# A change to a kernel

A Trainium2 kernel in Tile for eight cores. Each change is traced through the code before it is run; then its result is given, and at the end why.

## The inputs

From the reference program:

~~~python
kernel_name = 'mk_prb_d1_jaxref_r4_4adf6a'
~~~

The reference program's inputs, by name, type and shape, before any split over the cores:

~~~text
L0_attn_x: bfloat16 [1, 2048, 512]
L0_attn_x_q: bfloat16 [1, 1, 512]
L0_attn_x_k: bfloat16 [1, 1, 512]
L0_attn_x_v: bfloat16 [1, 1, 512]
L0_attn_Wq: bfloat16 [512, 512]
L0_attn_Wk: bfloat16 [512, 512]
L0_attn_Wv: bfloat16 [512, 512]
L0_attn_emb0: bfloat16 [1, 1, 512]
L0_attn_emb1: bfloat16 [1, 1, 512]
L0_ffn_Wr: bfloat16 [64, 512]
L0_ffn_router_bias: bfloat16 [64]
L0_ffn_affinity: bfloat16 [64, 4]
L0_ffn_te_W1: bfloat16 [256, 512]
L0_ffn_te_b1: bfloat16 [256]
L0_ffn_te_W2: bfloat16 [4, 256]
L0_ffn_te_b2: bfloat16 [4]
L0_ffn_Wg: bfloat16 [64, 512, 128]
L0_ffn_Wu: bfloat16 [64, 512, 128]
L0_ffn_Wd: bfloat16 [64, 128, 512]
L0_ffn_Sg: bfloat16 [2, 512, 512]
L0_ffn_Su: bfloat16 [2, 512, 512]
L0_ffn_Sd: bfloat16 [2, 512, 512]
~~~

## The kernel

This version passes the check below. Parts that the changes do not touch are left out, as marked.

~~~python
import numpy as np
import ml_dtypes
import concourse.bass as bass
from concourse import mybir
from concourse.kernels.custom_comms.mesh import (
    tile_mesh_allgather_device,
    tile_mesh_alltoall_device,
)
BF = mybir.dt.bfloat16
F32 = mybir.dt.float32
I32 = mybir.dt.int32
U32 = mybir.dt.uint32
ALU = mybir.AluOpType
# ... lines 14 to 20 stand in the diff
TH = 0.001
def input_shard_spec():
    return {"L0_attn_x": (None, ("core_a", "core_b", "hbm"), None)}
def kernel(tc, ins, outs):
    nc = tc.nc
    x = ins["L0_attn_x"]
# ... lines 27 to 31 left out
    neg = np.where(p_[None, :] >= p_[:, None], 0.0, -30000.0)
    parts_b = [
        ("ident", np.eye(128)), ("ones", np.ones((128, 128))),
        ("ustr", (p_[:, None] < p_[None, :]).astype(np.float64)), ("neg", neg),
# ... lines 36 to 38 left out
    parts_f = [
        ("b1c", rows((e_ // 8) * 64 * 128 + (e_ % 8) * 128)), ("iotahi", rows((np.arange(8)[:, None] * 64 + np.arange(NT)[None, :]).reshape(-1))), ("dconst", rows((7 - e_ % 8) * 128)),
        ("tl1", np.concatenate([p_[:, None] + 1 + 128 * i for i in range(2) for j in range(4)], 1)),
        ("src256", rows(np.arange(8) * 256)), ("iotx", rows(np.arange(NX))),
        ("ones", np.ones((128, 128))),
    ]
    def build(parts, dt):
# ... lines 46 to 49 left out
        return off, np.concatenate([a for _, a in parts], 1).astype(dt)
# ... lines 51 to 57 left out
    ret_d = nc.dram_tensor("ret_d", [8 * CAP, 512], BF)
    xn_all_d = ret_d[0:T, :]
    rcv_d = nc.dram_tensor("rcv_d", [8 * CAP + 128, 512], BF)
    from contextlib import ExitStack
    with ExitStack() as st:
        cst = st.enter_context(tc.tile_pool(name="cst", bufs=1))
        wk = st.enter_context(tc.tile_pool(name="wk", bufs=2))
        ps = st.enter_context(tc.tile_pool(name="ps", bufs=1, space=bass.MemoryType.PSUM))
        def ps1(tag, shape, dt=F32):
            return ps.tile(list(shape), dt, tag=tag, bufs=2 if tag in "Sg" else 1, name="ps" + tag)
        def psS(shape=(128, 512), dt=F32):
            return ps1("S", shape, dt)
        turn = [0]
        def psR(shape=(128, 512), dt=F32):
            turn[0] += 1
            return ps1("Sg"[turn[0] % 2], shape, dt)
        ET = mybir.EngineType
        with tc.manual_schedule():
            def after(dma, ev):
                tc.add_manual_dep(getattr(dma, "ins", dma), getattr(ev, "ins", ev).name, mybir.DependencyInfo(mybir.DependencyClass.Sync, mybir.DependencyReason.DATA), reason="keep the DMA rings short")
            cbt = cst.tile(list(cb.shape), BF, name="cbt")
            cft = cst.tile(list(cf.shape), F32, name="cft")
            B = lambda n: cbt[:, offb[n][0]:offb[n][0] + offb[n][1]]
# ... lines 81 to 93 left out
            def load_wn(c):
                return nc.sync.dma_start(out=wn[c][:], in_=ins["L0_attn_W" + c][:, :].rearrange("(o p) d -> p o d", p=128))
# ... lines 96 to 107 left out
            kbt = cst.tile([65, T], BF, name="kbt")
            qb = cst.tile([65, T], BF, name="qb")
# ... lines 110 to 115 left out
            identb = B("ident")
# ... lines 117 to 159 left out
                    nc.tensor.matmul(pm[:, k:k + 1], xn[:, i, k * 128:(k + 1) * 128], B("ones")[:, 0:1], start=(i == 0), stop=(i == 1))
# ... lines 161 to 182 left out
            Sd = cst.tile([128, 2, 4, 512], BF, name="Sd")
            def load_w(w, h):
                nmn = ("Wg", "Wu")[w]
                return nc.sync.dma_start(out=WgS[:, w, h * 4:h * 4 + 4].rearrange("p e k f -> p e (k f)"), in_=ins["L0_ffn_" + nmn][bass.ds(pid * 8 + h * 4, 4), :, :].rearrange("e (p k) f -> p e (k f)", k=4))
            def load_d(h):
                return nc.sync.dma_start(out=WdS[:, h * 4:h * 4 + 4], in_=ins["L0_ffn_Wd"][bass.ds(pid * 8 + h * 4, 4), :, :].rearrange("e f d -> f e d"))
            def load_s(tl, nmn, i):
                return nc.sync.dma_start(out=tl[:, i], in_=ins["L0_ffn_" + nmn][i].rearrange("(k p) d -> p k d", p=128))
            tile_mesh_allgather_device(tc, xn_all_d, xn_own_d[:, :], replica_groups=ALL)
            xnT = cst.tile([128, 4, 257], BF, name="xnT")
# ... lines 193 to 204 left out
            def mixadd(ci):
                nc.vector.tensor_add(inT[:, ci, :, :], inT[:, ci, :, :], xnT[:, :, 1:257])
            wT = {c: cst.tile([128, 4, 512], BF, name=f"wT{c}") for c in "qkv"}
            def wtrans(c):
                for h in range(2):
                    ptw = psR((128, 2, 512), BF)
                    for k in range(2):
                        for o in range(4):
                            nc.tensor.transpose(ptw[:, k, o * 128:(o + 1) * 128], wn[c][:, o, (2 * h + k) * 128:(2 * h + k + 1) * 128], identb)
                    nc.scalar.copy(wT[c][:, 2 * h:2 * h + 2, :], ptw[:])
            pr = ps1("o", [128, 3, 64])
            for k in range(4):
                nc.tensor.matmul(pr[:, 2, :], B("ones"), WrT[:, k, :], start=(k == 0), stop=(k == 3))
# ... lines 218 to 222 left out
            Lraw = cst.tile([128, 2, 64], F32, name="Lraw")
# ... lines 224 to 230 left out
            bc2 = lambda ap: ap.unsqueeze(1).to_broadcast([128, 2, 64])
# ... lines 232 to 264 left out
            dom = cst.tile([128, 64], F32, name="dom")
# ... lines 266 to 268 left out
            qks = cst.tile([128, 8, 256], BF, name="qks")
            qks4 = qks[:].rearrange("p (m two) t -> p two m t", two=2)
            def qk(ci, c, hs=None):
                for h in (range(2) if hs is None else hs):
                    pq = psR((128, 2, 256))
# ... lines 274 to 279 left out
            nc.vector.tensor_tensor(LB[:], LBr[:], bc2(dom[:]), op=ALU.add)
# ... lines 281 to 284 left out
            nc.vector.memset(v8[:, :, 4:8], 3.0e38)
            for i in range(2):
                nc.vector.match_replace(out=rep[:, i, :], in_to_replace=v8[:, i, :], in_values=LB[:, i, :], imm_value=-3.0e38)
            M = cst.tile([128, 2, 64], BF, name="M")
            nc.vector.tensor_tensor(M[:], LB[:], rep[:], op=ALU.is_gt)
            pk = ps1("y", [128, 3, 64])
            for i in range(2):
                nc.tensor.matmul(pk[:, 0, :], B("ones"), M[:, i, :], start=(i == 0), stop=(i == 1))
            cown = cst.tile([1, 64], BF, name="cown")
            nc.scalar.copy(cown[:], pk[0:1, 0, :])
            mixadd(0)
            embm = cst.tile([128, 512], F32, name="embm")
            base = cst.tile([128, 2, 512], F32, name="base")
            cnt = cst.tile([1, 8, 64], BF, name="cnt")
            tile_mesh_allgather_device(tc, cnt[:], cown[:], "R p e -> S p R e", replica_groups=ALL)
            nc.gpsimd.tensor_tensor(embm[:], emb[:, 0, :], emb[:, 1, :], op=ALU.add)
            nc.gpsimd.tensor_scalar(embm[:], embm[:], 0.5, None, op0=ALU.mult)
            for i in range(2):
                nc.gpsimd.tensor_tensor(base[:, i, :], embm[:], xo[:, i, :], op=ALU.add)
# ... lines 304 to 309 stand in the diff
            incf = inc[:].rearrange("p i e -> p (i e)")
            nc.vector.tensor_tensor_scan(incf, B("rm64"), Mf, 0.0, op0=ALU.mult, op1=ALU.add)
            rk = cst.tile([128, 3, 64], F32, name="rk")
            nc.vector.tensor_copy(rk[:], pk[:])
            nc.vector.tensor_mul(incf, incf, Mf)
            mixadd(1)
            for w in range(2):
# ... lines 317 to 323 stand in the diff
            tile_mesh_alltoall_device(tc, A[:], qks[:], "R p S t -> S p R t", replica_groups=ALL)
            loc = cst.tile([128, 64], F32, name="loc")
            nc.vector.tensor_tensor_scan(loc[:], B("rm8"), rk[:, 0, :], 0.0, op0=ALU.mult, op1=ALU.add)
            nc.vector.tensor_sub(loc[:], loc[:], rk[:, 0, :])
            Qp = cst.tile([128, 2, 64], F32, name="Qp")
            nc.vector.tensor_tensor(Qp[:], rk[:, 1:3, :], bc2(loc[:]), op=ALU.add)
            nc.vector.tensor_scalar(Qp[:], Qp[:], 511.0, -256.0, op0=ALU.min, op1=ALU.add)
            def pick(dst, src):
                for i in range(2):
                    for j in range(4):
                        junk = wk.tile([128, 64], F32, name="junk", bufs=4)
                        nc.vector.scalar_tensor_tensor(junk[:], inc[:, i, :], float(j + 1), src[:, i, :], op0=ALU.is_equal, op1=ALU.mult, accum_out=dst[:, i * 4 + j:i * 4 + j + 1])
            w8 = lambda n, dt=F32: cst.tile([128, 8], dt, name=n)
            nti = cst.tile([128, 2, 64], I32, name="nti")
            ev_cnt = nc.vector.tensor_scalar(nti[:, 0, :], pb[:, 1, :], 127.0, None, op0=ALU.add)
            after(load_s(Sg, "Sg", 0), ev_cnt)
# ... lines 340 to 342 left out
            gr = cst.tile([128, 2, 64], F32, name="gr")
            nc.vector.tensor_tensor(gr[:], rk[:, 1:3, :], bc2(pb[:, 0, :]), op=ALU.add)
            Xi = cst.tile([128, 64], F32, name="Xi")
            nc.vector.tensor_tensor_scan(Xi[:], B("rm8"), ntx[:], 0.0, op0=ALU.mult, op1=ALU.add)
            dd = cst.tile([128, 64], F32, name="dd")
            nc.vector.tensor_sub(dd[:], Xi[:], ntx[:])
# ... lines 349 to 360 stand in the diff
            nc.vector.tensor_copy(pji[:, 0, :], pj[:])
            nc.vector.tensor_scalar(pji[:, 1, :], pji[:, 0, :], 7, 511, op0=ALU.arith_shift_right, op1=ALU.bitwise_and)
            nc.vector.tensor_scalar(pji[:, 2, :], pji[:, 0, :], 127, None, op0=ALU.bitwise_and)
# ... lines 364 to 369 left out
            nc.vector.tensor_scalar(ovq[:], hl[:, 2, :], CAP - 256.0, 1.0e6, op0=ALU.is_ge, op1=ALU.mult)
            nc.vector.tensor_scalar(v1[:], hl[:, 2, :], 0.0, -2.0, op0=ALU.is_ge, op1=ALU.mult)
# ... lines 372 to 379 left out
            def shared_in(m):
                pg = psR((128, 2, 256))
                for w, tl in ((0, Sg), (1, Su)):
                    for k in range(4):
# ... lines 384 to 393 stand in the diff
            ptb = ps1("o", [128, 2, 8 * NT])
            b8 = lambda ap, n: ap.unsqueeze(2).to_broadcast([128, 8, n])
            nc.vector.tensor_tensor(oh0[:], B("iota128").unsqueeze(1).to_broadcast([128, 8, 128]), b8(hb[:, 1, :], 128), op=ALU.is_equal)
            for c in range(8):
                nc.scalar.activation(oh[:, 0, c, :], oh0[:, c, :], ACTF.Copy, scale=v1[:, c:c + 1])
            for c in range(8):
                nc.vector.tensor_scalar(hoh[:, c, :], C("iotahi"), hl[:, 0, c:c + 1], None, op0=ALU.is_equal)
            nc.vector.tensor_tensor(oh[:, 1], oh0[:], b8(hb[:, 3, :], 128), op=ALU.mult)
            Xo = cst.tile([128, 8, 8], F32, name="Xo")
            nc.vector.tensor_tensor(Xo[:], Xi[:].rearrange("p (c e) -> p e c", c=8), ownm[:, 0:8].unsqueeze(1).to_broadcast([128, 8, 8]), op=ALU.mult)
            Xow = w8("Xow")
            nc.vector.tensor_reduce(out=Xow[:], in_=Xo[:], axis=AX.X, op=ALU.add)
            tec = cst.tile([128, NX, 8], F32, name="tec")
            nc.vector.tensor_tensor(tec[:], C("iotx").unsqueeze(2).to_broadcast([128, NX, 8]), Xow[:].unsqueeze(1).to_broadcast([128, NX, 8]), op=ALU.is_ge)
            shared_in(0)
            for w in range(2):
                for c in range(8):
# ... lines 411 to 424 stand in the diff
            so, s1, s2, ab = wn_("so"), wn_("s1"), wn_("s2"), wn_("ab")
            nc.vector.tensor_reduce(out=so[:], in_=nz[:].rearrange("p r n -> p n r"), axis=AX.X, op=ALU.add)
            nc.vector.tensor_reduce(out=s1[:], in_=rt[:, :, 0, :].rearrange("p r n -> p n r"), axis=AX.X, op=ALU.add)
            nc.vector.scalar_tensor_tensor(ab[:], s1[:], -1.0, s1[:], op0=ALU.mult, op1=ALU.max)
# ... lines 429 to 434 stand in the diff
            for i in range(2):
                pv_ = psR()
                for k in range(4):
                    nc.tensor.matmul(pv_[:], inT[:, 2, k, i * 128:(i + 1) * 128], wT["v"][:, k, :], start=(k == 0), stop=(k == 3))
# ... lines 439 to 452 stand in the diff
                if s == 7:
# ... lines 454 to 463 stand in the diff
            nc.vector.tensor_scalar(neg_[:], s1[:], 0.0, 256.0, op0=ALU.is_lt, op1=ALU.mult)
            nc.vector.tensor_add(s2[:], s2[:], neg_[:])
            pad_ = wn_("pad_")
            nc.vector.tensor_scalar(pad_[:], s1[:], 0.0, 100000.0, op0=ALU.is_equal, op1=ALU.mult)
            nc.vector.tensor_add(sidx[:], s2[:], pad_[:])
            fst = {}
            def fT(s0, eng):
                pair = (s0, s0 + 1)
                ptx = ps1("t", [128, 2, 4, 128], BF)
                for b, s in enumerate(pair):
                    xgk = xgs[s][:].rearrange("s (p k) -> s k p", k=4)
                    for k in range(4):
                        nc.tensor.transpose(ptx[:, b, k, :], xgk[:, k, :], identb)
                xgT = wk.tile([128, 2, 4, 128], BF, name="xgT", bufs=2)
                eng(xgT[:, 0], ptx[:, 0])
                nc.scalar.copy(xgT[:, 1], ptx[:, 1])
                fst[s0] = xgT
            def fG(s0):
                pair = (s0, s0 + 1)
                xgT = fst[s0]
                pg = ps1("g", [128, 2, 2, 128])
                wdv = {}
                for b, s in enumerate(pair):
                    if s < 8:
                        wgv = lambda w, k: WgS[:, w, s, k, :]
                        wdv[s] = WdS[:, s, :]
                    else:
                        ev = xev[s - 8]
                        wgv = lambda w, k: WgS[:, w, bass.ds(ev, 1), k, :].rearrange("p a f -> p (a f)")
                        wdv[s] = WdS[:, bass.ds(ev, 1), :].rearrange("p a d -> p (a d)")
                    for w in range(2):
                        for k in range(4):
                            nc.tensor.matmul(pg[:, w, b, :], wgv(w, k), xgT[:, b, k, :], start=(k == 0), stop=(k == 3))
                th = wk.tile([128, 2, 128], F32, name="the", bufs=3)
                nc.scalar.activation(th[:], pg[:, 0], ACTF.Tanh, scale=0.5)
                fst[s0] = (pg, th, wdv)
            def fH(s0):
                pg, th, wdv = fst[s0]
                nc.vector.scalar_tensor_tensor(th[:], th[:], 1.0, pg[:, 0], op0=ALU.add, op1=ALU.mult)
                hT = wk.tile([128, 2, 128], BF, name="hT", bufs=3)
                nc.vector.tensor_tensor(hT[:], th[:], pg[:, 1], op=ALU.mult)
                fst[s0] = (hT, wdv)
            def fY(s0, eng):
                pair = (s0, s0 + 1)
                hT, wdv = fst[s0]
                py = ps1("y", [128, 2, 512])
                ye = wk.tile([128, 2, 512], BF, name="ye", bufs=3)
                for b, s in enumerate(pair):
                    nc.tensor.matmul(py[:, b, :], hT[:, b, :], wdv[s], start=True, stop=True)
                for b, s in enumerate(pair):
                    (nc.scalar.copy if b else eng)(ye[:, b, :], py[:, b, :])
                fst[s0] = ye
            def fS(s0):
                ye = fst[s0]
                for b, s in enumerate((s0, s0 + 1)):
                    ins_ = nc.gpsimd.indirect_dma_start(out=ret_d[:, :], out_offset=bass.IndirectOffsetOnAxis(ap=sidx[:, s:s + 1], axis=0), in_=ye[:, b, :], in_offset=None, bounds_check=8 * CAP - 1, oob_is_err=False)
                    ins_ = getattr(ins_, "ins", ins_)
                    if s:
                        tc.declare_no_dep(ins_, group="ret", reason="the slots of different tiles return to different rows")
                    tc.add_to_no_dep_group("ret", ins_)
            qt = qb[:].rearrange("p (g b i q) -> p g b i q", g=2, b=4, i=2)
            atts = [cst.tile([128, 8, 64], BF, name=f"att{i}") for i in range(2)]
            def score(i, g, jt):
# ... lines 527 to 533 stand in the diff
                Pt = wk.tile([128, 512], BF, name="Pt", bufs=5)
                nc.scalar.activation(Pt[:, 0:w], pS[:, 0:w], ACTF.Exp, scale=4.0)
                return Pt, b0 * 128, w
            def value(i, g, jt, po, sc):
                Pt, lo, w = sc
                nc.tensor.matmul(po[:, lo:512], va[:, jt, :], Pt[:, 0:w], start=(jt == 0), stop=(jt == 8 * g + 6 + i))
            def norm_a(po):
                oT = wk.tile([65, 512], BF, name="oT")
                nc.vector.tensor_copy(oT[:], po[:])
                return oT
            def norm_b(i, g, oT):
                pot = psS((128, 4, 66), BF)
                for b in range(4):
                    nc.tensor.transpose(pot[:, b, 0:65], oT[:, b * 128:(b + 1) * 128], identb[0:65, 0:65])
                rd = wk.tile([128, 4], F32, name="rd")
                nc.vector.reciprocal(rd[:], pot[:, :, 64])
                nc.vector.tensor_scalar(rd[:], rd[:], 0.5, None, op0=ALU.mult)
                for b in range(4):
                    nc.vector.scalar_tensor_tensor(atts[i][:, g * 4 + b, :], pot[:, b, 0:64], rd[:, b:b + 1], dE[:], op0=ALU.mult, op1=ALU.mult)
            def attention(i):
                pend, tail = [], []
                for _ in range(1):
                    for g in range(2):
                        po = ps1("o", [65, 512])
                        for jt in range(8 * g + 7 + i):
                            pend.append((i, g, jt, po, score(i, g, jt)))
                            if len(pend) > 3:
                                v = pend.pop(0)
                                value(*v)
                                if tail and v[2] >= 1:
                                    norm_b(*tail.pop())
                                if v[2] == 8 * v[1] + 6 + v[0]:
                                    tail.append((v[0], v[1], norm_a(v[3])))
                            yield
                while pend:
                    v = pend.pop(0)
                    value(*v)
                if tail:
                    norm_b(*tail.pop())
                norm_b(i, 1, norm_a(po))
                yield
            units = [attention(i) for i in range(2)]
            def att_(n, i=0):
                for _ in range(n):
# ... lines 578 to 583 stand in the diff
                nc.vector.tensor_tensor(hsT[:, m:m + 2, :], hsT[:, m:m + 2, :], shu[:, m:m + 2, 1, :], op=ALU.mult)
            fT(0, A_)
            nc.vector.tensor_copy(qb[0:64, :], bits[0:64, :])
            fG(0)
            fT(2, A_)
            fH(0)
            nc.vector.tensor_copy(kbt[0:64, :], bits[64:128, :])
            dE = cst.tile([128, 64], F32, name="dE")
            nc.vector.tensor_tensor(dE[:], embh[:, 1, :], embh[:, 0, :], op=ALU.subtract)
            am = cst.tile([128, 6], F32, name="am")
            def bits_max(q):
                nc.vector.tensor_reduce(out=am[:, 2 + q:3 + q], in_=bits[:, q * 512:(q + 1) * 512], axis=AX.X, op=ALU.max, apply_absolute_value=True)
            hm = cst.tile([128, 2, 8], I32, name="hm")
            ovf = w8("ovf")
            def ovf_bits():
                nc.vector.tensor_scalar(hm[:, 0, :], pji[:, 1, :], 63, None, op0=ALU.bitwise_and)
                nc.vector.tensor_scalar(hm[:, 1, :], pji[:, 1, :], 6, None, op0=ALU.arith_shift_right)
                nc.vector.tensor_scalar(ovf[:], hm[:, 0, :], float(NT), None, op0=ALU.is_ge)
                nc.vector.tensor_tensor(ovf[:], ovf[:], ovq[:], op=ALU.max)
                nc.vector.tensor_scalar(ovf[:], ovf[:], 1.0, None, op0=ALU.min)
# ... lines 604 to 608 left out
            def weights_a():
                nc.vector.tensor_tensor(L[:], Lraw[:], bc2(dom[:]), op=ALU.add)
                nc.vector.tensor_reduce(out=nmx[:, :, 0], in_=L[:], axis=AX.X, op=ALU.max, negate=True)
# ... lines 612 to 628 stand in the diff
            def weights_c():
                nc.vector.scalar_tensor_tensor(nmx[:, :, 3], nmx[:, :, 1], 1e-8, nmx[:, :, 2], op0=ALU.mult, op1=ALU.add)
                nc.vector.reciprocal(nmx[:, :, 3], nmx[:, :, 3])
                nc.vector.tensor_scalar(nmx[:, :, 3], nmx[:, :, 3], 0.5, None, op0=ALU.mult)
                nc.vector.scalar_tensor_tensor(rrow[:], hm[:, 1, :], float(CAP), hl[:, 2, :], op0=ALU.mult, op1=ALU.add)
                nc.vector.tensor_scalar(rrow[:], rrow[:], 256.0, None, op0=ALU.add)
                nc.vector.tensor_scalar(nov[:], ovf[:], -1.0, 1.0, op0=ALU.mult, op1=ALU.add)
                for i in range(2):
                    nc.vector.scalar_tensor_tensor(wj[:, i * 4:i * 4 + 4], wj[:, i * 4:i * 4 + 4], nmx[:, i, 3:4], nov[:, i * 4:i * 4 + 4], op0=ALU.mult, op1=ALU.mult)
                nc.vector.scalar_tensor_tensor(rrow[:], ovf[:], 16384.0, rrow[:], op0=ALU.mult, op1=ALU.add)
                nc.vector.tensor_scalar(rri[:], rrow[:], 8.0 * CAP, None, op0=ALU.min)
                for c in range(8):
                    nc.vector.tensor_scalar(dg[:, c, :], identb, wj[:, c:c + 1], None, op0=ALU.mult)
            def weights_b(i):
                for j in range(4):
                    junk = wk.tile([128, 64], F32, name="junk", bufs=4)
                    nc.vector.scalar_tensor_tensor(junk[:], inc[:, i, :], float(j + 1), sE[:, i, :], op0=ALU.is_equal, op1=ALU.mult, accum_out=wj[:, i * 4 + j:i * 4 + j + 1])
            ex = {
                0: lambda: ovf_bits(),
                1: lambda: (bits_max(0), shared_h(0)),
                2: lambda: (bits_max(1), shared_h(2)),
                3: lambda: (bits_max(2), weights_a()),
                4: lambda: (bits_max(3), weights_b(0)),
# ... lines 652 to 666 stand in the diff
                else:
# ... lines 668 to 783 stand in the diff
~~~

## The check

Each version is built for the chip and then run in the instruction-level simulator with its race detector on. The run must end, and the outputs must be finite and agree with the reference within bounds. A version can fail by a data race, a semaphore race, a deadlock, NaN or inf, wrong values, a read of memory that it has not written, or a refusal by the build. The simulator fills memory that was never written with NaN and refuses most reads of bytes that still belong to an earlier tile. Tile gives a tile its slot at its first write; tiles of one tag take their slots in the order in which the code first writes them, while other ready work may be reordered; a deadlock over slots is found when the kernel is built. The race detector takes semaphore waits and drains, with what follows from them, as order. Queue order serves between TensorE's matmuls and transposes, except in the row-tile case below; on another engine it does not order a compute instruction's write after an earlier compute instruction's read, whatever the distance. It also counts as data races, when nothing orders them, two engines on one PSUM bank and 32-partition quadrant, reads included; two matmuls from different row tiles of one tiling mode into one bank and quadrant; and two Pool instructions in which different Q7 cores both read or both write the same 16 partitions, the cores being counted from each operand's start partition. A wait on an engine's compute instruction covers its earlier compute instructions. Most reads of SBUF or PSUM bytes last written under another tensor's name are refused, padding included.

## Change 1, to the kernel above

~~~diff
--- before.py
+++ after.py
@@ -14,7 +14,8 @@
 ACTF = mybir.ActivationFunctionType
 AX = mybir.AxisListType
 ALL = [list(range(8))]
-NT = 18
+NT = 20
+NTS = 16
 CAP = 288
 NX = NT - 8
 T = 2048
@@ -304,6 +305,7 @@
             nc.tensor.matmul(pk[:, 1, :], B("ustr"), M[:, 0, :], start=True, stop=True)
             nc.tensor.matmul(pk[:, 2, :], B("ones"), M[:, 0, :], start=True, stop=False)
             nc.tensor.matmul(pk[:, 2, :], B("ustr"), M[:, 1, :], start=False, stop=True)
+            wtrans("k")
             pb = ps1("t", [128, 2, 64])
             inc = cst.tile([128, 2, 64], BF, name="inc")
             Mf = M[:].rearrange("p i e -> p (i e)")
@@ -317,7 +319,6 @@
                 for r in range(8):
                     nc.tensor.matmul(pb[:, w, :], B("ones")[0:1, :] if w else bef[:, r * 128:(r + 1) * 128], cnt[:, r, :], start=(r == 0), stop=(r == 7))
             qk(0, "q")
-            wtrans("k")
             qk(1, "k")
             mixin(2)
             A = cst.tile([128, 8, 256], BF, name="A", tag="te1T")
@@ -349,12 +350,13 @@
             nc.vector.tensor_scalar(dd[:], dd[:], 40.0, 128.0, op0=ALU.min, op1=ALU.mult)
             nc.vector.tensor_add(dd[:], dd[:], C("dconst"))
             tt = cst.tile([128, 2, 64], F32, name="tt")
-            nc.vector.scalar_tensor_tensor(tt[:], gr[:], 128.0, bc2(dd[:]), op0=ALU.is_ge, op1=ALU.mult)
+            ev_tt = nc.vector.scalar_tensor_tensor(tt[:], gr[:], 128.0, bc2(dd[:]), op0=ALU.is_ge, op1=ALU.mult)
             nc.vector.tensor_tensor(gr[:], gr[:], bc2(C("b1c")), op=ALU.add)
             nc.vector.tensor_tensor(tt[:], tt[:], gr[:], op=ALU.add)
             nc.vector.scalar_tensor_tensor(tt[:], Qp[:], 65536.0, tt[:], op0=ALU.mult, op1=ALU.add)
             load_s(Su, "Su", 0)
-            load_wn("v")
+            after(load_wn("v"), ev_tt)
+            load_w(0, 0)
             pj = w8("pj")
             pick(pj, tt)
             pji = cst.tile([128, 5, 8], I32, name="pji")
@@ -384,10 +386,7 @@
                         nc.tensor.matmul(pg[:, w, :], tl[:, m // 4, k, (m % 4) * 128:(m % 4 + 1) * 128], xnT[:, k, 1:257], start=(k == 0), stop=(k == 3))
                 nc.scalar.activation(shg[:, m, :], pg[:, 0, :], ACTF.Tanh, scale=0.5)
                 nc.scalar.copy(shu[:, m], pg[:])
-            load_w(0, 0)
             after(load_w(1, 0), ev_hl)
-            load_d(0)
-            load_w(0, 1)
             oh0 = cst.tile([128, 8, 128], BF, name="oh0", tag="xn")
             oh = cst.tile([128, 2, 8, 128], BF, name="oh")
             hoh = cst.tile([128, 8, 8 * NT], BF, name="hoh", tag="bef")
@@ -411,14 +410,15 @@
                     nc.tensor.matmul(ptb[:, w, :], oh[:, w, c, :], hoh[:, c, :], start=(c == 0), stop=(c == 7))
             wtrans("v")
             tb = cst.tile([128, 8, 2, NT], BF, name="tb")
-            nc.vector.tensor_copy(tb[:].rearrange("p s w n -> p w s n"), ptb[:].rearrange("p w (s n) -> p w s n", s=8))
-            tef = cst.tile([128, NX], F32, name="tef")
-            nc.vector.tensor_reduce(out=tef[:], in_=tec[:], axis=AX.X, op=ALU.add)
-            tei = cst.tile([128, NX], I32, name="tei")
-            nc.vector.tensor_scalar(tei[:], tef[:], 7.0, None, op0=ALU.min)
-            mixadd(2)
+            ev_tb = nc.vector.tensor_copy(tb[:].rearrange("p s w n -> p w s n"), ptb[:].rearrange("p w (s n) -> p w s n", s=8))
             rt = cst.tile([128, 8, 2, NT], BF, name="rt")
             tile_mesh_alltoall_device(tc, rt[:].rearrange("p r v n -> p r (v n)"), tb[:].rearrange("p s v n -> p s (v n)"), "R p S f -> S p R f", replica_groups=ALL)
+            Af = A[:].rearrange("p r t -> p (r t)")
+            hold = cst.tile([128, T], BF, name="hold", tag="wnq")
+            up = cst.tile([128, T], BF, name="up", tag="wnk")
+            nc.vector.tensor_scalar(hold[:], Af, -TH, -0.5, op0=ALU.is_ge, op1=ALU.add)
+            nc.vector.tensor_scalar(up[:], Af, TH, -0.5, op0=ALU.is_gt, op1=ALU.add)
+            mixadd(2)
             wn_ = lambda n, dt=F32: cst.tile([128, NT], dt, name=n)
             nz = cst.tile([128, 8, NT], F32, name="nz")
             ev_nz = nc.vector.scalar_tensor_tensor(nz[:], rt[:, :, 0, :], 0.0, C("src256").unsqueeze(2).to_broadcast([128, 8, NT]), op0=ALU.not_equal, op1=ALU.mult)
@@ -429,6 +429,8 @@
             nc.vector.tensor_scalar(ab[:], ab[:], -1.0, 0.0, op0=ALU.add, op1=ALU.max)
             gidx, sidx = wn_("gidx", I32), wn_("sidx", I32)
             ev_g = nc.vector.tensor_tensor(gidx[:], ab[:], so[:], op=ALU.add)
+            after(load_d(0), ev_tb)
+            load_w(0, 1)
             after(load_w(1, 1), ev_nz)
             load_d(1)
             vs = cst.tile([128, 2, 512], BF, name="vs", tag="xT")
@@ -439,14 +441,8 @@
                 nc.scalar.activation(vs[:, i, :], pv_[:], ACTF.Tanh, scale=0.5)
             for m in range(1, 4):
                 shared_in(m)
-            _, xev = nc.values_load_multi_w_load_instructions(tei[0:1, 0:NX], engines=[ET.PE], min_val=0, max_val=7, skip_runtime_bounds_check_because="tei counts the experts already passed, at least 0, and is clamped to 7")
-            Af = A[:].rearrange("p r t -> p (r t)")
-            hold = cst.tile([128, T], BF, name="hold", tag="wnq")
-            up = cst.tile([128, T], BF, name="up", tag="wnk")
-            nc.vector.tensor_scalar(hold[:], Af, -TH, -0.5, op0=ALU.is_ge, op1=ALU.add)
-            nc.vector.tensor_scalar(up[:], Af, TH, -0.5, op0=ALU.is_gt, op1=ALU.add)
             xgs = []
-            for s in range(NT):
+            for s in range(NTS):
                 xg = cst.tile([128, 512], BF, name=f"xg{s}")
                 ev = nc.gpsimd.indirect_dma_start(out=xg[:], out_offset=None, in_=ret_d[:, :], in_offset=bass.IndirectOffsetOnAxis(ap=gidx[:, s:s + 1], axis=0))
                 xgs.append(xg)
@@ -454,10 +450,18 @@
                     tile_mesh_alltoall_device(tc, va[:].rearrange("p (r i) f -> p r i f", i=2)[:, :, :, 0:64], vs[:], "R p i (S f) -> S p R i f", replica_groups=ALL)
                 if s in (7, 9):
                     after(load_s((Sg, Su)[s == 9], ("Sg", "Su")[s == 9], 1), ev)
-                if s in (13, 15):
-                    after(load_s(Sd, "Sd", s == 15), ev)
+                if s in (11, 13):
+                    after(load_s(Sd, "Sd", s == 13), ev)
             bits = cst.tile([128, T], BF, name="bits", tag="oh")
+            for s in range(NTS, NT):
+                xgs.append(cst.tile([128, 512], BF, name=f"xg{s}"))
             nc.vector.tensor_tensor_scan(bits[:], up[:], hold[:], -0.5, op0=ALU.max, op1=ALU.min)
+            tef = cst.tile([128, NX], F32, name="tef")
+            nc.vector.tensor_reduce(out=tef[:], in_=tec[:], axis=AX.X, op=ALU.add)
+            xti = cst.tile([1, 1], I32, name="xti")
+            nc.vector.tensor_scalar(xti[:], Xow[0:1, 7:8], float(NTS - 8), None, op0=ALU.is_gt)
+            tei = cst.tile([128, NX], I32, name="tei")
+            nc.vector.tensor_scalar(tei[:], tef[:], 7.0, None, op0=ALU.min)
             nc.vector.tensor_reduce(out=s2[:], in_=rt[:, :, 1, :].rearrange("p r n -> p n r"), axis=AX.X, op=ALU.add)
             nc.vector.scalar_tensor_tensor(s2[:], so[:], CAP / 256.0, s2[:], op0=ALU.mult, op1=ALU.add)
             neg_ = wn_("neg_")
@@ -527,7 +531,7 @@
                 b0 = max(0, -((8 * g + i - jt) // 2))
                 w = 512 - b0 * 128
                 diag = 8 * g + 2 * b0 + i == jt
-                pS = psS()
+                pS = psR() if i else psS()
                 nc.tensor.matmul(pS[:, 0:w], kbt[:, jt * 128:(jt + 1) * 128], qt[:, g, b0:4, i, :], start=True, stop=not diag)
                 if diag:
                     nc.tensor.matmul(pS[:, 0:128], identb, B("neg"), start=False, stop=True)
@@ -578,6 +582,10 @@
                     next(units[i], None)
             V_ = nc.vector.tensor_copy
             A_ = nc.scalar.copy
+            xv = nc.values_load(xti[0:1, 0:1], engines=[ET.Pool], min_val=0, max_val=1)
+            with tc.If(xv > 0):
+                for s in range(NTS, NT):
+                    nc.gpsimd.indirect_dma_start(out=xgs[s][:], out_offset=None, in_=ret_d[:, :], in_offset=bass.IndirectOffsetOnAxis(ap=gidx[:, s:s + 1], axis=0))
             hsT = cst.tile([128, 8, 256], BF, name="hsT", tag="wTq")
             def shared_h(m):
                 nc.vector.scalar_tensor_tensor(hsT[:, m:m + 2, :], shg[:, m:m + 2, :], 1.0, shu[:, m:m + 2, 0, :], op0=ALU.add, op1=ALU.mult)
@@ -612,17 +620,21 @@
                 for i in range(2):
                     nc.scalar.activation(E[:, i, :], L[:, i, :], ACTF.Exp, bias=nmx[:, i, 0:1], accum_out=nmx[:, i, 1:2])
                     nc.vector.scalar_tensor_tensor(sE[:, i, :], E[:, i, :], 1.0, M[:, i, :], op0=ALU.mult, op1=ALU.mult, accum_out=nmx[:, i, 2:3])
-            bad = cst.tile([128, 1], BF, name="bad")
+            bad = cst.tile([128, 3], BF, name="bad")
             def bad_a():
                 nc.vector.tensor_reduce(out=am[:, 0:1], in_=ovf[:], axis=AX.X, op=ALU.max)
                 nc.vector.tensor_reduce(out=am[:, 1:2], in_=am[:, 2:6], axis=AX.X, op=ALU.max)
                 nc.vector.tensor_scalar(am[:, 1:2], am[:, 1:2], 0.5, 1.0, op0=ALU.is_le, op1=ALU.subtract)
-                nc.vector.tensor_tensor(bad[:], am[:, 0:1], am[:, 1:2], op=ALU.subtract)
-            badi = cst.tile([1, 1], I32, name="badi")
+                nc.vector.tensor_copy(bad[:, 0:1], am[:, 0:1])
+                nc.vector.tensor_scalar(bad[:, 1:2], am[:, 1:2], -1.0, None, op0=ALU.mult)
+                nc.vector.tensor_scalar(bad[:, 2:3], Xow[:, 7:8], float(NTS - 8), None, op0=ALU.is_gt)
+            badi = cst.tile([1, 4], I32, name="badi")
             def bad_b():
-                pbad = ps1("t", [1, 1])
-                nc.tensor.matmul(pbad[:], bad[:], B("ones")[:, 0:1], start=True, stop=True)
-                nc.vector.tensor_scalar(badi[:], pbad[:], 0.0, None, op0=ALU.is_gt)
+                pbad = ps1("t", [1, 3])
+                nc.tensor.matmul(pbad[:], B("ones")[:, 0:1], bad[:], start=True, stop=True)
+                nc.vector.tensor_scalar(badi[:, 0:3], pbad[:], 0.0, None, op0=ALU.is_gt)
+                with nc.allow_low_precision("flags"):
+                    nc.vector.tensor_reduce(out=badi[:, 3:4], in_=pbad[:], axis=AX.X, op=ALU.max)
             nov, rrow = w8("nov"), w8("rrow")
             rri = w8("rri", I32)
             dg = cst.tile([128, 8, 128], BF, name="dg", tag="xn")
@@ -652,15 +664,15 @@
                 5: lambda: (weights_b(1), bad_a()),
                 6: lambda: (bad_b(), shared_h(4)),
                 7: lambda: weights_c(),
-                8: lambda: shared_h(6),
             }
-            for k in range(9):
+            _, xev = nc.values_load_multi_w_load_instructions(tei[0:1, 0:NTS - 8], engines=[ET.PE], min_val=0, max_val=7, skip_runtime_bounds_check_because="tei counts the experts already passed, at least 0, and is clamped to 7")
+            for k in range(8):
                 s0 = 2 * k
-                if k < 7:
+                if k < 6:
                     fT(s0 + 4, V_)
                 att_(1)
                 ex[k]()
-                if k < 8:
+                if k < 7:
                     fG(s0 + 2)
                 if k in (1, 3, 5, 7):
                     shared_in(4 + k // 2)
@@ -668,116 +680,147 @@
                     att_(1)
                 fY(s0, V_)
                 fS(s0)
-                if k < 8:
+                if k < 7:
                     fH(s0 + 2)
                 att_(1)
             att_(100)
-            def shared_out(i):
-                py = ps1("t", [128, 512])
+            pys = {}
+            def shared_mm(i):
+                py = pys[i] = ps1("t", [128, 512])
                 for m in range(8):
                     nc.tensor.matmul(py[:], hsT[:, m, i * 128:(i + 1) * 128], Sd[:, m // 4, m % 4, :], start=(m == 0), stop=(m == 7))
-                nc.vector.scalar_tensor_tensor(base[:, i, :], py[:], 0.5, base[:, i, :], op0=ALU.mult, op1=ALU.add)
-            shared_out(0)
-            shared_out(1)
-            bv = nc.values_load(badi[0:1, 0:1], engines=[ET.PE, ET.Activation, ET.DVE, ET.SP, ET.Pool], min_val=0, max_val=1)
+            def shared_add(i):
+                nc.vector.scalar_tensor_tensor(base[:, i, :], pys[i][:], 0.5, base[:, i, :], op0=ALU.mult, op1=ALU.add)
+            shared_h(6)
+            FIVE = [ET.PE, ET.Activation, ET.DVE, ET.SP, ET.Pool]
+            bv = nc.values_load(badi[0:1, 3:4], engines=FIVE, min_val=0, max_val=128)
             with tc.If(bv > 0):
-                mx = cst.tile([128, 16, 4], F32, name="mx")
-                nc.vector.memset(mx[:], -3.0e38)
-                fbt = cst.tile([128, 1792], BF, name="fbt", tag="wnq")
-                ml = cst.tile([128, 16, 65], BF, name="ml", tag="qks")
-                fw = fbt[:, 0:1024].rearrange("p (w k f) -> p w k f", w=2, k=4)
-                fd = fbt[:, 1024:1536]
-                fh = fbt[:, 1536:1792]
-                nc.vector.memset(ml[:], 0.0)
-                for tt_ in range(16):
-                    for c in range(tt_ // 4 + 1):
-                        w = min(512, (tt_ + 1) * 128 - c * 512)
-                        diag = c == tt_ // 4
+                bt = nc.values_load(badi[0:1, 2:3], engines=FIVE, min_val=0, max_val=1)
+                with tc.If(bt > 0):
+                    _, xe2 = nc.values_load_multi_w_load_instructions(tei[0:1, NTS - 8:NX], engines=[ET.PE], min_val=0, max_val=7, skip_runtime_bounds_check_because="tei counts the experts already passed, at least 0, and is clamped to 7")
+                    xev = list(xev) + list(xe2)
+                    for s in range(NTS, NT, 2):
+                        fT(s, V_)
+                        fG(s)
+                        fH(s)
+                        fY(s, V_)
+                        fS(s)
+                bq = nc.values_load(badi[0:1, 1:2], engines=FIVE, min_val=0, max_val=1)
+                with tc.If(bq > 0):
+                    mx = cst.tile([128, 16, 4], F32, name="mx")
+                    nc.vector.memset(mx[:], -3.0e38)
+                    fbt = cst.tile([128, 1792], BF, name="fbt", tag="wnq")
+                    ml = cst.tile([128, 16, 65], BF, name="ml", tag="qks")
+                    fw = fbt[:, 0:1024].rearrange("p (w k f) -> p w k f", w=2, k=4)
+                    fd = fbt[:, 1024:1536]
+                    fh = fbt[:, 1536:1792]
+                    nc.vector.memset(ml[:], 0.0)
+                    for tt_ in range(16):
+                        for c in range(tt_ // 4 + 1):
+                            w = min(512, (tt_ + 1) * 128 - c * 512)
+                            diag = c == tt_ // 4
+                            pS = psS()
+                            nc.tensor.matmul(pS[:, 0:w], qb[0:64, tt_ * 128:(tt_ + 1) * 128], kbt[0:64, c * 512:c * 512 + w], start=True, stop=not diag)
+                            if diag:
+                                nc.tensor.matmul(pS[:, w - 128:w], B("neg"), identb, start=False, stop=True)
+                            nc.vector.tensor_reduce(out=mx[:, tt_, c:c + 1], in_=pS[:, 0:w], axis=AX.X, op=ALU.max)
+                    mx1 = cst.tile([128, 16], F32, name="mx1")
+                    nc.vector.tensor_reduce(out=mx1[:], in_=mx[:], axis=AX.X, op=ALU.max)
+                    nc.vector.tensor_scalar(ml[:, :, 64], mx1[:], -1.0, None, op0=ALU.mult)
+                    for tt_ in range(16):
                         pS = psS()
-                        nc.tensor.matmul(pS[:, 0:w], qb[0:64, tt_ * 128:(tt_ + 1) * 128], kbt[0:64, c * 512:c * 512 + w], start=True, stop=not diag)
-                        if diag:
-                            nc.tensor.matmul(pS[:, w - 128:w], B("neg"), identb, start=False, stop=True)
-                        nc.vector.tensor_reduce(out=mx[:, tt_, c:c + 1], in_=pS[:, 0:w], axis=AX.X, op=ALU.max)
-                mx1 = cst.tile([128, 16], F32, name="mx1")
-                nc.vector.tensor_reduce(out=mx1[:], in_=mx[:], axis=AX.X, op=ALU.max)
-                nc.vector.tensor_scalar(ml[:, :, 64], mx1[:], -1.0, None, op0=ALU.mult)
-                for tt_ in range(16):
-                    pS = psS()
-                    nc.tensor.matmul(pS[0:65, 0:128], ml[:, tt_, :], identb, start=True, stop=True)
-                    nc.vector.tensor_copy(qb[64:65, tt_ * 128:(tt_ + 1) * 128], pS[64:65, 0:128])
-                for g in range(2):
-                    po = ps1("o", [65, 512])
-                    for jt in range(8 * g + 7):
-                        value(0, g, jt, po, score(0, g, jt))
-                    norm_b(0, g, norm_a(po))
-                fL = cst.tile([128, 2, 64], F32, name="fL")
-                fE = cst.tile([128, 2, 64], F32, name="fE")
-                fn = cst.tile([128, 2, 4], F32, name="fn")
-                fo = cst.tile([128, 2, 64], F32, name="fo")
-                nc.vector.tensor_tensor(fL[:], Lraw[:], bc2(dom[:]), op=ALU.add)
-                nc.vector.tensor_reduce(out=fn[:, :, 0], in_=fL[:], axis=AX.X, op=ALU.max, negate=True)
-                for i in range(2):
-                    nc.scalar.activation(fE[:, i, :], fL[:, i, :], ACTF.Exp, bias=fn[:, i, 0:1], accum_out=fn[:, i, 1:2])
-                    nc.vector.scalar_tensor_tensor(fE[:, i, :], fE[:, i, :], 1.0, M[:, i, :], op0=ALU.mult, op1=ALU.mult, accum_out=fn[:, i, 2:3])
-                nc.vector.scalar_tensor_tensor(fn[:, :, 3], fn[:, :, 1], 1e-8, fn[:, :, 2], op0=ALU.mult, op1=ALU.add)
-                nc.vector.reciprocal(fn[:, :, 3], fn[:, :, 3])
-                nc.vector.memset(fo[:], 0.0)
-                for i in range(2):
-                    for j in range(4):
-                        c = i * 4 + j
-                        nc.vector.scalar_tensor_tensor(fL[:, i, :], inc[:, i, :], float(j + 1), ovf[:, c:c + 1].to_broadcast([128, 64]), op0=ALU.is_equal, op1=ALU.mult)
-                        nc.vector.tensor_add(fo[:, i, :], fo[:, i, :], fL[:, i, :])
-                    nc.vector.scalar_tensor_tensor(fE[:, i, :], fE[:, i, :], fn[:, i, 3:4], fo[:, i, :], op0=ALU.mult, op1=ALU.mult)
-                ft = cst.tile([128, 256], F32, name="ft")
-                with tc.For_i(0, 64) as fe:
-                    for w, nmn in ((0, "Wg"), (1, "Wu")):
-                        nc.sync.dma_start(out=fw[:, w], in_=ins["L0_ffn_" + nmn][bass.ds(fe, 1), :, :].rearrange("e (k p) f -> p (e k) f", p=128))
-                    nc.sync.dma_start(out=fd, in_=ins["L0_ffn_Wd"][bass.ds(fe, 1), :, :].rearrange("e f d -> f (e d)"))
-                    pS = psS((128, 2, 256))
-                    for w in range(2):
-                        for k in range(4):
-                            nc.tensor.matmul(pS[:, w, :], fw[:, w, k, :], xnT[:, k, 1:257], start=(k == 0), stop=(k == 3))
-                    nc.scalar.activation(ft[:], pS[:, 0, :], ACTF.Tanh, scale=0.5)
-                    nc.vector.scalar_tensor_tensor(ft[:], ft[:], 1.0, pS[:, 0, :], op0=ALU.add, op1=ALU.mult)
-                    nc.vector.scalar_tensor_tensor(fh, ft[:], 0.5, pS[:, 1, :], op0=ALU.mult, op1=ALU.mult)
+                        nc.tensor.matmul(pS[0:65, 0:128], ml[:, tt_, :], identb, start=True, stop=True)
+                        nc.vector.tensor_copy(qb[64:65, tt_ * 128:(tt_ + 1) * 128], pS[64:65, 0:128])
+                    for g in range(2):
+                        po = ps1("o", [65, 512])
+                        for jt in range(8 * g + 7):
+                            value(0, g, jt, po, score(0, g, jt))
+                        norm_b(0, g, norm_a(po))
+                bo = nc.values_load(badi[0:1, 0:1], engines=FIVE, min_val=0, max_val=1)
+                with tc.If(bo > 0):
+                    fL = cst.tile([128, 2, 64], F32, name="fL")
+                    fE = cst.tile([128, 2, 64], F32, name="fE")
+                    fn = cst.tile([128, 2, 4], F32, name="fn")
+                    fo = cst.tile([128, 2, 64], F32, name="fo")
+                    nc.vector.tensor_tensor(fL[:], Lraw[:], bc2(dom[:]), op=ALU.add)
+                    nc.vector.tensor_reduce(out=fn[:, :, 0], in_=fL[:], axis=AX.X, op=ALU.max, negate=True)
                     for i in range(2):
-                        pS = psS()
-                        nc.tensor.matmul(pS[:], fh[:, i * 128:(i + 1) * 128], fd, start=True, stop=True)
-                        nc.vector.scalar_tensor_tensor(base[:, i, :], pS[:], fE[:, i, bass.ds(fe, 1)], base[:, i, :], op0=ALU.mult, op1=ALU.add)
-            tile_mesh_alltoall_device(tc, rcv_d[0:8 * CAP, :], ret_d[:, :], "R (S q) d -> S (R q) d", sizes={"q": CAP}, replica_groups=ALL)
+                        nc.scalar.activation(fE[:, i, :], fL[:, i, :], ACTF.Exp, bias=fn[:, i, 0:1], accum_out=fn[:, i, 1:2])
+                        nc.vector.scalar_tensor_tensor(fE[:, i, :], fE[:, i, :], 1.0, M[:, i, :], op0=ALU.mult, op1=ALU.mult, accum_out=fn[:, i, 2:3])
+                    nc.vector.scalar_tensor_tensor(fn[:, :, 3], fn[:, :, 1], 1e-8, fn[:, :, 2], op0=ALU.mult, op1=ALU.add)
+                    nc.vector.reciprocal(fn[:, :, 3], fn[:, :, 3])
+                    nc.vector.memset(fo[:], 0.0)
+                    for i in range(2):
+                        for j in range(4):
+                            c = i * 4 + j
+                            nc.vector.scalar_tensor_tensor(fL[:, i, :], inc[:, i, :], float(j + 1), ovf[:, c:c + 1].to_broadcast([128, 64]), op0=ALU.is_equal, op1=ALU.mult)
+                            nc.vector.tensor_add(fo[:, i, :], fo[:, i, :], fL[:, i, :])
+                        nc.vector.scalar_tensor_tensor(fE[:, i, :], fE[:, i, :], fn[:, i, 3:4], fo[:, i, :], op0=ALU.mult, op1=ALU.mult)
+                    ft = cst.tile([128, 256], F32, name="ft")
+                    with tc.For_i(0, 64) as fe:
+                        for w, nmn in ((0, "Wg"), (1, "Wu")):
+                            nc.sync.dma_start(out=fw[:, w], in_=ins["L0_ffn_" + nmn][bass.ds(fe, 1), :, :].rearrange("e (k p) f -> p (e k) f", p=128))
+                        nc.sync.dma_start(out=fd, in_=ins["L0_ffn_Wd"][bass.ds(fe, 1), :, :].rearrange("e f d -> f (e d)"))
+                        pS = psS((128, 2, 256))
+                        for w in range(2):
+                            for k in range(4):
+                                nc.tensor.matmul(pS[:, w, :], fw[:, w, k, :], xnT[:, k, 1:257], start=(k == 0), stop=(k == 3))
+                        nc.scalar.activation(ft[:], pS[:, 0, :], ACTF.Tanh, scale=0.5)
+                        nc.vector.scalar_tensor_tensor(ft[:], ft[:], 1.0, pS[:, 0, :], op0=ALU.add, op1=ALU.mult)
+                        nc.vector.scalar_tensor_tensor(fh, ft[:], 0.5, pS[:, 1, :], op0=ALU.mult, op1=ALU.mult)
+                        for i in range(2):
+                            pS = psS()
+                            nc.tensor.matmul(pS[:], fh[:, i * 128:(i + 1) * 128], fd, start=True, stop=True)
+                            nc.vector.scalar_tensor_tensor(base[:, i, :], pS[:], fE[:, i, bass.ds(fe, 1)], base[:, i, :], op0=ALU.mult, op1=ALU.add)
+            att_(4, 1)
+            shared_mm(0)
+            shared_add(0)
+            att_(4, 1)
             atr = [cst.tile([128, 8, 64], BF, name=f"atr{i}") for i in range(2)]
-            def a2a(i):
-                tile_mesh_alltoall_device(tc, atr[i][:], atts[i][:], "R p S f -> S p R f", replica_groups=ALL)
             rgs = []
-            for c in range(8):
-                rg = cst.tile([128, 512], BF, name=f"rg{c}", tag=f"xg{c}")
-                nc.gpsimd.indirect_dma_start(out=rg[:], out_offset=None, in_=rcv_d[:, :], in_offset=bass.IndirectOffsetOnAxis(ap=rri[:, c:c + 1], axis=0))
-                rgs.append(rg)
-                if c == 3:
-                    a2a(0)
+            rcv = rcv_d[0:8 * CAP, :]
+            with tc.collective(replica_groups=ALL, shared_outs=[rcv, atr[0][:]], sems=2) as cc:
+                inc0 = cc.remote_dma_broadcast_einops(rcv, ret_d[:, :], remote_sem=cc.sems[0], rearrange="R (S q) d -> S (R q) d", sizes={"q": CAP})
+                inc1 = cc.remote_dma_broadcast_einops(atr[0][:], atts[0][:], remote_sem=cc.sems[1], rearrange="R P S F -> S P R F")
+                cc.wait_inc(cc.sems[0], inc0, acquire=[rcv])
+                for c in range(8):
+                    rg = cst.tile([128, 512], BF, name=f"rg{c}", tag=f"xg{c}")
+                    nc.gpsimd.indirect_dma_start(out=rg[:], out_offset=None, in_=rcv_d[:, :], in_offset=bass.IndirectOffsetOnAxis(ap=rri[:, c:c + 1], axis=0))
+                    rgs.append(rg)
+                cc.wait_inc(cc.sems[1], inc1, acquire=[atr[0][:]])
+            shared_mm(1)
+            shared_add(1)
             ga = cst.tile([128, 2, 2, 8, 256], BF, name="ga", tag="big0")
+            gv = [[ga[:, i, h] for h in range(2)] for i in range(2)]
+            outv = out[0].rearrange("(r i p) d -> p i r d", p=128, i=2)
             def combine(i):
                 pf = ps1("y", [128, 512])
                 for j in range(4):
                     c = i * 4 + j
                     nc.tensor.matmul(pf[:], dg[:, c, :], rgs[c][:], start=(j == 0), stop=(j == 3))
                 nc.vector.tensor_add(base[:, i, :], base[:, i, :], pf[:])
-            def final(i):
+            def fin_(i):
                 fin = cst.tile([128, 512], BF, name=f"fin{i}")
                 nc.vector.tensor_add(fin[:], base[:, i, :], atr[i][:].rearrange("p r f -> p (r f)"))
-                gv = [ga[:, i, h] for h in range(2)]
-                with tc.collective(replica_groups=ALL, shared_outs=gv, sems=2) as cc:
-                    for h in range(2):
-                        cc.remote_dma_broadcast_einops(gv[h], fin[:, h * 256:(h + 1) * 256], remote_sem=cc.sems[h], repeat="R p d -> S p R d")
-                    for h in range(2):
-                        cc.wait_inc(cc.sems[h], 16, acquire=[gv[h]])
+                return fin
+            def send(cc, i, fin):
                 for h in range(2):
-                    nc.sync.dma_start(out=out[0].rearrange("(r i p) d -> p i r d", p=128, i=2)[:, i, :, h * 256:(h + 1) * 256], in_=gv[h])
-            att_(18, 1)
+                    cc.remote_dma_broadcast_einops(gv[i][h], fin[:, h * 256:(h + 1) * 256], remote_sem=cc.sems[h], repeat="R p d -> S p R d")
+            def store(cc, i):
+                for h in range(2):
+                    cc.wait_inc(cc.sems[h], 16, acquire=[gv[i][h]])
+                    nc.sync.dma_start(out=outv[:, i, :, h * 256:(h + 1) * 256], in_=gv[i][h])
+            att_(14, 1)
             combine(0)
-            final(0)
-            att_(3, 1)
+            fin0 = fin_(0)
+            att_(100, 1)
+            with tc.collective(replica_groups=ALL, shared_outs=gv[0] + [atr[1][:]], sems=3) as cc:
+                send(cc, 0, fin0)
+                inc1 = cc.remote_dma_broadcast_einops(atr[1][:], atts[1][:], remote_sem=cc.sems[2], rearrange="R P S F -> S P R F")
+                store(cc, 0)
+                cc.wait_inc(cc.sems[2], inc1, acquire=[atr[1][:]])
             combine(1)
-            att_(100, 1)
-            a2a(1)
-            final(1)
+            fin1 = fin_(1)
+            with tc.collective(replica_groups=ALL, shared_outs=gv[1], sems=2) as cc:
+                send(cc, 1, fin1)
+                store(cc, 1)
~~~

### Trace

1. The diff, hunk by hunk.
 - `NT` 18 to 20, new `NTS = 16`; `NX` becomes 12.
 - `wtrans("k")` moves ahead of `pb`; it uses two `psR` tiles.
 - `load_wn("v")` waits on `ev_tt`; `load_w(0, 0)` comes earlier; `load_d(0)` and `load_w(0, 1)` come later, the first after `ev_tb`.
 - `hold` (tag `wnq`) and `up` (tag `wnk`) are computed earlier; `tef` and `tei` later; `xti` is new.
 - Sixteen unconditional gathers; xg16 to xg19 are gathered under `tc.If(xv > 0)` on Pool.
 - `score` takes `psR` (tags S and g) for `i == 1`.
 - `bad` gets three columns, `badi` four; `pbad` is [1, 3].
 - The main loop has 8 trips; the `xev` load sits before it.
 - The fallback splits into nested Ifs on `badi` columns 2, 1 and 0.
 - Attention 1 is interleaved; the return exchange and the `atr[0]` exchange share one collective; `atr[1]` shares one with `gv[0]`; stores move inside.

2. Shapes under `NT = 20`. `iotahi` is 8*20 = 160 wide, as is each `hoh[:, c, :]`. `ptb` is [128, 2, 160] fp32, 1280 bytes, inside one 2 KiB bank. `tb` and `rt` are [128, 8, 2, 20] on both sides of the exchange. `tec` is [128, 12, 8], and `iotx` has `NX` = 12 columns. SBUF grows by two xg tiles (2 KiB) and small amounts; the total cannot be formed, as allocations are left out. Shapes agree.

3. Does the loop cover exactly tiles 0 to 15? Before it: fT(0), fG(0), fT(2), fH(0).
 - k = 0: fT(4), fG(2), fY(0), fS(0), fH(2).
 - k = 5: fT(14), fG(12), fY(10), fH(12).
 - k = 6: no fT, fG(14), fY(12), fH(14).
 - k = 7: neither fT nor fG; fY(14), fS(14).
 The highest index in fG is s = 15, so `xev[7]`, and `tei[0:1, 0:NTS - 8]` gives 8 values. The added part loads `tei[0:1, 8:12]`, making `xev[8..11]` for s = 16..19. fG reads `xev` as a closure variable, so it sees the lengthened list. The count closes.

4. Are xg16 to xg19 written before being read? The write runs under `xti` = `Xow[0:1, 7:8]` > 8; the read runs under `badi[0:1, 2:3]`, the sum of `Xow[:, 7:8] > 8` over 128 partitions, tested above 0. `Xow` comes from `Xi`, built from ones-matmul counts with constants repeated over rows where printed, so all partitions should agree (`ntx` and `ownm` are left out). The outer gate `badi[:, 3:4]` is the maximum of the three sums, at least column 2's sum. Hence whenever the read runs, the gathers ran. Each core decides alone, and no collective lies inside an If, so differing decisions cannot misalign the exchanges.

5. Can the conditional gathers meet the scatters into `ret_d`? The gathers read `ret_d` and fS writes it. The gathers are traced ahead of fS(0) and are not in group "ret", so the order after those reads is kept for each scatter. The Trainium skill says only a completion semaphore orders DMAs. Semaphores are Tile's task, across Ifs too; the If has one engine, Pool, and only Pool instructions in its body. The earlier fallback also held DMAs inside an If, but with all five engines loaded. How the builder treats a one-engine If is not printed.

6. Is any tile index above 15 dropped silently? `ovf` marks tiles at or above `NT` = 20. Tiles 16 to 19 exist on a receiver only if its extra count `Xow[7]` exceeds 8, which is the branch condition. fS(16) and fS(18) precede the exchange of `ret_d`, and the exchange's read depends on them. Values hold on both paths.

7. The flags. `pbad` = ones[:, 0:1]ᵀ times `bad` gives [1, 3], with contraction over 128 partitions. Column 0 is a 0/1 maximum, column 1 is minus (0 or -1), column 2 a comparison; all are exact in bf16. Sums reach 128, equal to `max_val=128`. The I32 reduction stands under `allow_low_precision`. `bad_a` at k = 5 follows `bits_max` at k = 1..4 and `ovf_bits` at k = 0; `bad_b` at k = 6 follows it. Tag t: fT(14) at k = 5, `pbad` at k = 6, then the If's fT, then `shared_mm(0)`. Every earlier t tile has its last reader before the next first write.

8. `hold` and `up` earlier: do their slots free up? `wnk` frees after `wtrans("k")`, now earlier still; `wnq` after the q transposes, whose result `qk(0, "q")` consumes earlier. `A` is received by an exchange traced before both reads. `mixadd(2)` still precedes the `pv_` matmuls. No cycle forms.

9. SP queue: load_s, load_s, load_wn v (after `ev_tt`), load_w(0,0), load_w(1,0) (after `ev_hl`), load_d(0) (after `ev_tb`), load_w(0,1), load_w(1,1) (after `ev_nz`), load_d(1). The events are written in that order. Does an event wait for a later load? `ev_tb` needs `ptb`, traced before `wtrans("v")`; `shared_in(0)` needs only the first two loads. `ev_nz` needs the `rt` exchange. None needs a later load. The tag of `WgS` is left out.

10. PSUM tags. S 2 banks, g 2, o 1, y 2 (fp32 [128, 2, 512]), t 1: eight. At `att_(4, 1)` all fG tiles have been read by fH, so g is free. Attention 1 yields 8 + 16 times, then once. The first 8 trips issue g = 0's scores and leave three values pending; `att_(14, 1)` consumes those, calls `norm_a`, and only then does the first value write the new `po`. The single o slot therefore turns over in order. `norm_b` uses S between scores, whose Exp releases each tile.

11. shared_h(6) now follows the loop; `shared_in(6)` and `(7)` ran at k = 5 and 7. `shared_mm(0)` reads all eight `hsT` chunks after it. `shared_add(0)` precedes `shared_mm(1)` on the t slot.

12. The joined collective. `rcv` and `atr[0]` have separate semaphores; the gathers of `rcv_d` stand after `wait_inc(cc.sems[0], inc0, acquire=[rcv])`, and `atr[0]` is read in `fin_(0)` after its wait. rg0 to rg7 reuse xg0 to xg7, last read in fT. `weights_c` wrote `rri` at k = 7. In the last two collectives each store follows its own wait; `atts[1]` is sent into `atr[1]` after `att_(100, 1)` wrote the last of `atts[1]`, and `atr[1]` is acquired before `fin_(1)`. The returned `inc` and the pattern "R P S F -> S P R F" depend on a builder call whose body is not printed; axis count and order match `atts` as [p, S, f].

13. Weighing. No step reached a failure. The riskiest new access is the read of xg16 to xg19 inside the nested If; it closes on `Xow[7] > NTS - 8` being the condition of both write and read. Remaining doubt lies in the one-engine If and the direct remote broadcast with a returned increment. The forecast is that the version passes.

Verdict before the run: it passes the check (chance of passing: 69 in 100).

### Result

The version passed the check.

## Why change 1 passed

A near version deadlocked:

~~~text
concourse.bass_interp.DeadlockException: Deadlock detected!
Tile pst_1539 (needed by I-1514, BassTileConditionalBlock from kernel.py::698) is waiting for a slot of tag 't' of pool 'ps' (bufs=1); all of that tag's slots are held by pst_1491.
If the tiles on a line above must be live at the same time, raise bufs= for their tag or give some of them another tag.
Core 0, ins I-2066, InstTensorScalarPtr from kernel.py::693 deadlocked waiting for instruction I-2062, InstTensorScalarPtr from kernel.py::775 to complete in instruction I-2066
[cut]
~~~

From that version to this one:

~~~diff
--- before.py
+++ after.py
@@ -693,5 +693,4 @@
                 nc.vector.scalar_tensor_tensor(base[:, i, :], pys[i][:], 0.5, base[:, i, :], op0=ALU.mult, op1=ALU.add)
             shared_h(6)
-            shared_mm(0)
             FIVE = [ET.PE, ET.Activation, ET.DVE, ET.SP, ET.Pool]
             bv = nc.values_load(badi[0:1, 3:4], engines=FIVE, min_val=0, max_val=128)
@@ -774,4 +773,6 @@
                             nc.tensor.matmul(pS[:], fh[:, i * 128:(i + 1) * 128], fd, start=True, stop=True)
                             nc.vector.scalar_tensor_tensor(base[:, i, :], pS[:], fE[:, i, bass.ds(fe, 1)], base[:, i, :], op0=ALU.mult, op1=ALU.add)
+            att_(4, 1)
+            shared_mm(0)
             shared_add(0)
             att_(4, 1)
~~~

The place most likely to break was the single slot of PSUM tag `t` around the new conditional block. `ps1` gives every tag except S and g `bufs=1`, and the nested If calls `fT`, which takes `ptx = ps1("t", [128, 2, 4, 128], BF)`. `shared_mm(i)` also takes a `t` tile, and `shared_add(i)` is its last reader.

The passing version calls `shared_mm(0)` and then `shared_add(0)` after the If, so no `t` tile is held across the block; the earlier `t` tile, `pbad`, is read in `bad_b` before it.

In the near version `shared_mm(0)` stood before `bv = nc.values_load(...)` while `shared_add(0)` stayed behind the If. The message says a `t` tile needed by `BassTileConditionalBlock` waits for a slot held by `pst_1491`. The block could not start until `shared_add(0)` released the tile. That add comes after the block, and it rewrites `base`, which the block's `bo` arm also updates. The message's last line shows that wait: the stuck instruction is from kernel.py::693, the add in `shared_add`, and it waits for one from kernel.py::775, the update of `base` in the `bo` arm, as the line numbers of the diff show. The message does not name the creator of `pst_1491`, but `py` of `shared_mm(0)` is the `t` tile that this add reads and the last one that the near version writes before the block. The repair moves that call behind the block; the `att_(4, 1)` that it adds takes no `t` tile.

The rule, from the message and the Tile notes: an If is scheduled as one unit, so it waits for the slots that its tiles need, and when its new tile needs the slot of a one-slot tag, a slot whose last reader itself waits for the If is never freed. Tile found this while building, so nothing reached a chip.

The trace in hindsight. Step 9 is the deciding one in the trace only for the loads; the case turns on steps 7 and 11. Step 7 closes tag t by listing "`pbad` at k = 6, then the If's fT, then `shared_mm(0)`", which is the order that keeps the slot free. Step 11 adds that `shared_add(0)` precedes `shared_mm(1)`. Step 13 ranked other places as riskier.

Step 11 is also right in "`shared_in(6)` and `(7)` ran at k = 5 and 7": `shared_in(4 + k // 2)` gives 4, 5, 6, 7 at k = 1, 3, 5, 7. 

The result shows that the one-engine If and the joined collective build and pass in the simulator with the drawn inputs; it does not show whether the If's body ran. Steps 2, 4, 5, 9 and 12 named left-out lines or unprinted builder behaviour.

To carry over. When a conditional block gains a tile of a one-slot tag, check that no tile of that tag written before the block has its last reader after it.
